# A change to a kernel

A Trainium2 kernel in raw Bass. Each change is traced through the code before it is run; then its result is given, and at the end why.

## The inputs

The reference program's inputs, by name, type and shape:

~~~text
x: float32 [2, 2048, 512]
ctx_768: float32 [2, 128, 384]
g_xattn: float32 [2]
g_ffn: float32 [2]
L0_xattn_Wq: float32 [512, 512]
L0_xattn_bq: float32 [512]
L0_xattn_Wkv: float32 [1024, 384]
L0_xattn_bkv: float32 [1024]
L0_xattn_Wo: float32 [512, 512]
L0_xattn_bo: float32 [512]
L0_ffn_w_router: float32 [512]
L0_ffn_W_qkv: float32 [1536, 512]
L0_ffn_W_out: float32 [512, 512]
L0_ffn_g1: float32 [512]
L0_ffn_g2: float32 [512]
L0_ffn_W1: float32 [1365, 512]
L0_ffn_W2: float32 [1365, 512]
L0_ffn_W3: float32 [512, 1365]
L1_xattn_Wq: float32 [512, 1024]
L1_xattn_Wk: float32 [384, 1024]
L1_xattn_Wv: float32 [384, 1024]
L1_xattn_Wo: float32 [1024, 512]
L1_xattn_bo: float32 [512]
L1_ffn_w1: float32 [2048, 512]
L1_ffn_conv_w: float32 [2048, 1, 3]
L1_ffn_conv_b: float32 [2048]
L1_ffn_w2: float32 [512, 2048]
~~~

## The kernel

This version passes the check below. Parts that the changes do not touch are left out, as marked.

~~~python
from contextlib import ExitStack, contextmanager
import numpy as np
import concourse.bass as bass
from concourse import mybir
ALU = mybir.AluOpType
ACT = mybir.ActivationFunctionType
AX = mybir.AxisListType
F32 = mybir.dt.float32
F32R = mybir.dt.float32r
BF16 = mybir.dt.bfloat16
I8 = mybir.dt.int8
I32 = mybir.dt.int32
P = 128
NB = 2
S = 2048
D = 512
KD = D // P
CTX = 128
DC = 384
KC = DC // P
H = 16
TILE = 512
# ... lines 23 to 25 left out
HG = 4
GROUPS = H // HG
CAP = 256
HALVES = CAP // P
SEL = NB * CAP
# ... lines 31 to 33 left out
MC = DH2 // P
# ... lines 35 to 42 left out
    def sem(name):
        handles.append(nc.alloc_semaphore(name=prefix + name))
        return handles[-1]
# ... lines 46 to 48 left out
def need(eng, sem, value):
    if not (isinstance(value, int) and value <= 0):
        eng.wait_ge(sem, value)
# ... lines 52 to 71 left out
def constants(nc, ctx, io):
    c = {}
    def sb(name, shape, dt):
        c[name] = ctx.enter_context(nc.sbuf_tensor(name, shape, dt))
        return c[name]
    ident, identb = sb("ident", [P, P], F32), sb("identb", [P, P], BF16)
    ones = sb("ones", [P, P], F32)
    pick = sb("pick", [P, HG, P], BF16)
    half = sb("minus_half", [P, SUB], F32)
    graw, gates = sb("gates_raw", [P, 4], F32), sb("gates", [P, 4], F32)
    made, loaded = ctx.enter_context(nc.semaphore("const_made")), ctx.enter_context(nc.semaphore("gates_loaded"))
# ... lines 83 to 85 left out
        def _(sp):
            for n, name in enumerate(("g_xattn", "g_ffn")):
                sp.dma_start(graw[:, 2 * n:2 * n + 2],
                             io[name].rearrange("(a n) -> a n", a=1).to_broadcast([P, 2])).then_inc(loaded, 16)
# ... lines 90 to 106 left out
        def _(act):
            act.wait_ge(loaded, 32)
            act.activation(gates[:, :], graw[:, :], ACT.Tanh).then_inc(tanhs, 1)
    return c
def context_tensors(nc, ctx, L):
    sb = lambda n, s, d: ctx.enter_context(nc.sbuf_tensor(L["name"] + n, s, d))
    kh, kl = (sb(n, [P, L["inner"] // P, NB, CTX], F32R) for n in ("k_high", "k_low"))
    return kh, kl, sb("V", [P, NB, L["inner"]], F32)
class ContextStage:
    def __init__(self, nc, ctx, sem, io, L, kept_tensors, banks, side=None):
        sb = lambda n, s: ctx.enter_context(nc.sbuf_tensor(L["name"] + n, s, F32, side=side))
        inner, MT = L["inner"], L["inner"] // P
        self.io, self.L, self.banks = io, L, banks
        self.kh, self.kl, self.V = kept_tensors
        self.cT, self.wk, self.wv = sb("ctxT", [P, KC, NB * CTX]), sb("wk", [P, KC, inner]), sb("wv", [P, KC, inner])
        self.kT = sb("kT", [P, MT, NB, CTX])
        if L["bias"]:
            self.bk, self.bv = sb("bk", [P, MT]), sb("bv", [P, inner])
        self.loaded, self.made, self.kept_k, self.kept_v, self.high, self.low = (
            sem("kv_" + n) for n in ("loaded", "made", "kept_k", "kept_v", "high", "low"))
# ... lines 127 to 129 left out
        rows = lambda x: x.rearrange("(k p) n -> p k n", p=P)
        io, L = self.io, self.L
# ... lines 132 to 173 left out
    def keep_v(self, act, parts=None):
# ... lines 175 to 183 left out
NC = S // P
def chosen_tensors(nc, ctx):
    sb = lambda n, s, d=F32: ctx.enter_context(nc.sbuf_tensor("S_" + n, s, d, side="right"))
# ... lines 187 to 193 left out
def narrow_attention(nc, io, cst, L, chosen):
    dh, inner = L["dh"], L["inner"]
    QT = inner // P
    name = L["name"]
    scale = float(dh) ** -0.5
# ... lines 199 to 202 left out
    with stage_semaphores(nc, name) as sem, ExitStack() as ctx, ExitStack() as main:
        sb = lambda n, s, d=F32: main.enter_context(nc.sbuf_tensor(name + n, s, d))
# ... lines 205 to 219 left out
        kh, kl, V = context_tensors(nc, main, L)
        wqh, wql = sb("wq_high", [P, KD, inner], F32R), sb("wq_low", [P, KD, inner], F32R)
        bq, bo = sb("bq", [P, QT]), sb("bo", [P, D])
        X = sb("x", [P, SUB, D])
        xt = [sb(f"xT{i}", [P, KD, P]) for i in range(2)]
        xh, xl = sb("xT_high", [P, KD, TILE], F32R), sb("xT_low", [P, KD, TILE], F32R)
        qh, ql = sb("q_high", [P, QT, TILE], F32R), sb("q_low", [P, QT, TILE], F32R)
        oT = [sb("oT0", [P, QT, TILE]), oT_last]
        wq = oT_last[:, :, :].rearrange("p q n -> p (q n)").rearrange("p (k n) -> p k n", k=KD)
        pr = sb("probs", [P, HG, TILE])
        rz = sb("rz", [P, TILE])
        stats, mv = sb("stats", [P, SUB, BN]), sb("mv", [P, SUB, 2])
        var, rstd = sb("var", [P, SUB]), sb("rstd", [P, SUB])
        mx = sb("mx", [P, SUB, HG])
        m2 = sb("m2", [P, SUB, P], BF16)
        mT = sb("mT", [P, TILE], BF16)
# ... lines 236 to 244 left out
        OB = ctx.enter_context(nc.psum_tensor(name + "OB", [P, TILE], F32))
        ZB = ctx.enter_context(nc.psum_tensor(name + "ZB", [P, TILE], F32))
# ... lines 247 to 252 left out
        w_in, b_in, k_in = sem("w_in"), sem("b_in"), sem("rank_consts_in")
# ... lines 254 to 256 left out
        wo_ok, bo_ok, m2z = sem("wo_scaled"), sem("bo_scaled"), sem("m2_zeroed")
# ... lines 258 to 260 left out
        m_mm, m_mx, m_hi, m_lo, m_tr, m_te = (sem(n) for n in (
            "m_scores", "m_max", "m_hi", "m_lo", "m_transposed", "mT_ready"))
        s_mm, s_ex = sem("s_made"), sem("probs_ready")
        z_mm, pv, z_r, o_ok = sem("z_made"), sem("pv_made"), sem("rz_ready"), sem("oT_ready")
# ... lines 265 to 272 left out
        part, ranked, hots, found, id_kept, id_ok = (sem(n) for n in (
# ... lines 274 to 320 left out
        def normalise(act, s):
            q = chunk_at(s, ROUTE)
            if q is not None:
# ... lines 324 to 328 left out
                act.activation(N2[n % 2][:, c, :], R[n % 2][:, c, :], ACT.Identity, bias=shift[:, c:c + 1],
                               scale=rstd2[:, c:c + 1]).then_inc(p_xn, 1)
        def add_gated(act, s):
            q = chunk_at(s, ROUTE)
            if q is not None:
                (n, c), k = divmod(q, SUB), q + 1
                act.wait_ge(p_sh, 3 * k)
                act.wait_ge(p_xn, k)
                act.wait_ge(p_st, k)
                act.activation(R[n % 2][:, c, :], R[n % 2][:, c, :], ACT.Identity, bias=offset[:, c:c + 1],
                               scale=gain[:, c:c + 1]).then_inc(p_done, 1)
# ... lines 340 to 445 left out
        def choose(dve, s):
            for b in range(NB):
                cols, end = slice(b * NC, (b + 1) * NC), NC * (b + 1)
# ... lines 449 to 474 left out
        block = main.enter_context(nc.Block())
        @block.sync
        def _(sp):
            rows = lambda x: x.rearrange("(k p) n -> p k n", p=P)
# ... lines 479 to 503 left out
        def _(pool):
# ... lines 505 to 510 left out
            def low_x(n, c):
                pool.wait_ge(x_hi, SUB * n + c + 1)
                pool.tensor_tensor(xl[:, :, c * P:(c + 1) * P], xt[c % 2][:, :, :], xh[:, :, c * P:(c + 1) * P].bitcast(F32),
                                   ALU.subtract).then_inc(x_lo, 1)
# ... lines 515 to 543 left out
        def _(act):
            def keep_xT(n, c):
                act.wait_ge(x_tr, SUB * n + c + 1)
                need(act, x_lo, SUB * n + c - 1)
                act.activation(xt[c % 2][:, :, :], TX[:, :, :], ACT.Copy).then_inc(x_te, 1)
# ... lines 549 to 551 left out
                act.activation(xh[:, :, c * P:(c + 1) * P], xt[c % 2][:, :, :], ACT.Copy).then_inc(x_hi, 1)
            def keep_mT(k):
                act.wait_ge(m_tr, k + 1)
                act.activation(mT[:, :], mps, ACT.Copy).then_inc(m_te, 1)
            def keep_q(n, m, bank=PJ):
                act.wait_ge(q_mm, QT * n + m + 1)
                act.activation(qh[:, m, :], bank[:, :], ACT.Identity, bias=bq[:, m:m + 1]).then_inc(q_hi, 1)
            def guess_rz(k):
                need(act, o_ok, k - 1)
                act.wait_ge(z_mm, k)
                act.activation(rz[:, :], ZB[:, :], ACT.Ln).then_inc(z_ln, 1)
                act.wait_ge(z_ln, k)
                act.activation(rz[:, :], rz[:, :], ACT.Exp, scale=-1.0).then_inc(z_ex, 1)
# ... lines 565 to 567 left out
            act.wait_ge(w_in, 32)
            for k in range(KD):
                act.activation(wqh[:, k, :], wq[:, k, :], ACT.Copy).then_inc(wq_hi, 1)
# ... lines 571 to 577 left out
            for k in range(QT):
                act.activation(wo[:, k, :], wo[:, k, :], ACT.Copy, scale=tg).then_inc(wo_ok, 1)
            keep_mT(0)
            for s in range(SLOTS):
                n, j = divmod(s, GROUPS)
                last = n == STEPS - 1
                for g in range(HG):
                    act.wait_ge(s_mm, HG * s + g + 1)
                    act.activation(pr[:, g, :], SC[:, g, :], ACT.Exp, scale=scale).then_inc(s_ex, 1)
                if not last:
                    keep_q(n + 1, j)
                guess_rz(s + 1)
                normalise(act, s)
                turn_x = j == GROUPS - 1 and n + 2 < STEPS
                if turn_x:
                    keep_xT(n + 2, 0)
                    keep_xT(n + 2, 1)
                if s + 1 < SLOTS:
                    keep_mT(s + 1)
# ... lines 597 to 606 stand in the diff
            def transpose_x(n, c):
                pe.wait_ge(ln_x, SUB * n + c + 1)
                need(pe, x_te, SUB * n + c)
                if c == 0:
                    need(pe, fin, SUB * (n - 3) + SUB - 1)
                for k in range(KD):
                    mm = pe.transpose(TX[:, k, :], X[:, c, k * P:(k + 1) * P], ident[:, :])
                mm.then_inc(x_tr, 1)
            def project_q(n, m, bank=PJ, banks=1):
                pe.wait_ge(x_hi, SUB * (n + 1))
                pe.wait_ge(x_lo, SUB * (n + 1))
                need(pe, q_ev, QT * n + m + 1 - banks)
                for k in range(KD):
                    for w, x in ((wqh, xh), (wql, xh), (wqh, xl)):
                        mm = pe.matmul(bank[:, :], w[:, k, m * P:(m + 1) * P], x[:, k, :],
                                       start=k == 0 and x is xh and w is wqh, stop=k == KD - 1 and x is xl)
                mm.then_inc(q_mm, 1)
            def scores_for_max(s):
                n, j = divmod(s, GROUPS)
                pe.wait_ge(q_ev, s + 1)
                for c in range(SUB):
                    toks = slice(c * P, (c + 1) * P)
                    for g, f in heads_of():
                        mm = pe.matmul(SC[:, g, toks], qh[f, j, toks], kh[f, j, n // LAPS, :], start=True, stop=True)
                mm.then_inc(m_mm, 1)
            def turn_maxima(k):
                pe.wait_ge(m_lo, k + 1)
                for c in range(SUB):
                    mm = pe.transpose(mps[:, c * P:(c + 1) * P], m2[:, c, :], cst["identb"][:, :])
                mm.then_inc(m_tr, 1)
            def weigh(s):
                n, j = divmod(s, GROUPS)
                for g in range(HG):
                    v = (HG * j + g) * dh
                    mm = pe.matmul(OB[g * PV:(g + 1) * PV, :], V[:, n // LAPS, v:v + PV], pr[:, g, :],
                                   start=True, stop=True)
                mm.then_inc(pv, 1)
            def rank_free(s):
                need(pe, row_kept, s - ROW + 1)
                need(pe, sum_kept, sum(summed_at(i) is not None for i in range(s + 1)))
# ... lines 647 to 657 left out
            pe.wait_ge(stage.low, 1)
            scores_for_max(0)
            turn_maxima(0)
            for s in range(SLOTS):
# ... lines 662 to 664 left out
                pe.wait_ge(m_te, s + 1)
# ... lines 666 to 669 left out
                for g, f in heads_of():
                    pe.matmul(SC[:, g, :], cst["pick"][f, g, :], mT[f, :], start=False, stop=True).then_inc(s_mm, 1)
# ... lines 672 to 675 left out
                pe.wait_ge(s_ex, HG * (s + 1))
# ... lines 677 to 712 left out
        def _(dve):
# ... lines 714 to 743 left out
            def maxima(k):
                dve.wait_ge(m_mm, k + 1)
                dve.tensor_reduce(mx[:, :, :], SC[:, :, :].rearrange("p g (c x) -> p c g x", x=CTX),
                                  AX.X, ALU.max).then_inc(m_mx, 1)
                dve.wait_ge(m_mx, k + 1)
                need(dve, m_tr, k)
                m = by_slot(m2[:, :, :])
                dve.tensor_copy(m[:, :, :, 0], mx[:, :, :]).then_inc(m_hi, 1)
                dve.wait_ge(m_hi, k + 1)
                dve.tensor_tensor(m[:, :, :, 1], mx[:, :, :], m[:, :, :, 0], ALU.subtract).then_inc(m_lo, 1)
            def divide(s):
                dve.wait_ge(pv, s + 1)
                dve.tensor_tensor(oT[s // GROUPS % 2][:, s % GROUPS, :], OB[:, :], rz[:, :], ALU.mult).then_inc(o_ok, 1)
# ... lines 757 to 791 left out
                def _(sp):
                    stage.load(sp)
                    prefetch(sp)
                    for n in (STEPS - 2, STEPS - 1):
                        store(sp, n)
                    for par in range(2):
                        sp.wait_ge(stored[par], 32 * LAPS)
                @block.gpsimd
                def _(pool):
                    for c in range(SUB):
                        post_scales(pool, STEPS - 1, c)
                    gather(pool, 1)
                    pool.wait_ge(chosen["got"], 16 * 2 * NB * HALVES)
# ... lines 805 to 835 left out
                def _(dve):
                    for s in range(SLOTS, VIRTUAL):
                        add_out(dve, s)
                        score(dve, s)
                        compare(dve, s)
                        choose(dve, s)
                    stage.low_k(dve)
        spare_banks = [SC[:, HG - 1, :], TXF, PJ[:, :]]
        yield finish, spare_banks
def wide_attention(nc, io, cst, L, context=None):
    dh, inner = L["dh"], L["inner"]
    QT = inner // P
# ... lines 848 to 850 left out
    scale = float(dh) ** -0.5
    tg = cst["gates"][:, L["gate"]:L["gate"] + 1]
    with stage_semaphores(nc, name) as sem, ExitStack() as ctx:
        sb = lambda n, s, d=F32: ctx.enter_context(nc.sbuf_tensor(name + n, s, d))
        kh, kl, V = context or context_tensors(nc, ctx, L)
        RING, OT = 2 * QG, QT // QG
# ... lines 857 to 859 left out
        X = sb("x", [P, SUB, D])
# ... lines 861 to 863 left out
        qh, ql = sb("q_high", [P, RING, TILE], F32R), sb("q_low", [P, RING, TILE], F32R)
# ... lines 865 to 868 left out
        oT = sb("oT", [P, 2, 2, OT, TILE], F32R)
        oh, ol = [oT[:, i, 0, :, :] for i in range(2)], [oT[:, i, 1, :, :] for i in range(2)]
        of = sb("o", [P, TILE]) if QG == 1 else None
        pr = sb("probs", [P, HG, TILE])
        rz = sb("rz", [P, TILE])
        stats, mv = sb("stats", [P, SUB, BN]), sb("mv", [P, SUB, 2])
        var, rstd = sb("var", [P, SUB]), sb("rstd", [P, SUB])
        mx = sb("mx", [P, SUB, HG])
        m2 = sb("m2", [P, SUB, P], BF16)
        mT = sb("mT", [P, TILE], BF16)
# ... lines 879 to 899 left out
        OB = ctx.enter_context(nc.psum_tensor(name + "OB", [P, TILE], F32))
        ZB = ctx.enter_context(nc.psum_tensor(name + "ZB", [P, TILE], F32))
# ... lines 902 to 905 left out
        w_in, b_in = sem("w_in"), sem("b_in")
# ... lines 907 to 910 left out
        wo_sc, wo_hi, wo_lo, bo_ok, m2z = (sem(n) for n in ("wo_scaled", "wo_high", "wo_low", "bo_scaled", "m2_zeroed"))
# ... lines 912 to 914 left out
        m_mm, m_mx, m_hi, m_lo, m_tr, m_te = (sem(n) for n in (
            "m_scores", "m_max", "m_hi", "m_lo", "m_transposed", "mT_ready"))
        s_mm, s_ex = sem("s_made"), sem("probs_ready")
        z_mm, pv, z_r = sem("z_made"), sem("pv_made"), sem("rz_ready")
        o_ok, o_hi, o_lo = sem("o_divided"), sem("oT_high"), sem("oT_low")
# ... lines 920 to 943 left out
        block = ctx.enter_context(nc.Block())
# ... lines 945 to 1075 left out
            def keep_mT(k):
                act.wait_ge(m_tr, k + 1)
                act.activation(mT[:, :], mps, ACT.Copy).then_inc(m_te, 1)
# ... lines 1079 to 1156 left out
        def _(pe):
# ... lines 1158 to 1182 left out
            def scores_for_max(n, par, j):
                pe.wait_ge(q_ev, QT * n + QG * (j + 1))
                for t in range(QG):
                    i = QG * j + t
                    for c in range(SUB):
                        toks = slice(c * P, (c + 1) * P)
                        for g, f in heads_of(t):
                            mm = pe.matmul(SC[:, g, toks], qh[f, i % RING, toks], kh[f, i, par, :], start=True, stop=True)
                mm.then_inc(m_mm, 1)
            def turn_maxima(k):
                pe.wait_ge(m_lo, k + 1)
                for c in range(SUB):
                    mm = pe.transpose(mps[:, c * P:(c + 1) * P], m2[:, c, :], cst["identb"][:, :])
                mm.then_inc(m_tr, 1)
            def weigh(n, par, j, t):
                if t:
                    pe.wait_ge(o_lo, QT * n + QG * j + t)
                elif QG > 1:
                    need(pe, o_lo, QT * n + QG * j)
                for g in range(HG):
                    v = (HG * j + g) * dh + t * PV
                    mm = pe.matmul(OB[g * PV:(g + 1) * PV, :], V[:, par, v:v + PV], pr[:, g, :],
                                   start=True, stop=True)
                mm.then_inc(pv, 1)
# ... lines 1207 to 1218 left out
            def step(lap, par):
                n = 2 * lap + par
                first = isinstance(lap, int) and n == 0
                last = is_last(lap, par, 1)
                for j in range(GROUPS):
# ... lines 1224 to 1235 left out
                    units = [] if first and j < 2 or first and QG == 1 else out_units(lap, par, j)
# ... lines 1237 to 1306 left out
        def _(dve):
# ... lines 1308 to 1388 left out
            def maxima(k):
                dve.wait_ge(m_mm, k + 1)
                dve.tensor_reduce(mx[:, :, :], SC[:, :, :].rearrange("p g (c x) -> p c g x", x=CTX),
                                  AX.X, ALU.max).then_inc(m_mx, 1)
                dve.wait_ge(m_mx, k + 1)
                need(dve, m_tr, k)
                m = by_slot(m2[:, :, :])
                dve.tensor_copy(m[:, :, :, :, 0], by_head(mx[:, :, :])).then_inc(m_hi, 1)
                dve.wait_ge(m_hi, k + 1)
                dve.tensor_tensor(m[:, :, :, :, 1], by_head(mx[:, :, :]), m[:, :, :, :, 0], ALU.subtract).then_inc(m_lo, 1)
            def divide(n, par, j, t):
                dve.wait_ge(pv, QT * n + QG * j + t + 1)
                if QG == 1 and j == 0:
                    need(dve, w_mm, UNITS * (n - 1))
                if QG > 1 and t == 0 and j % 2 == 0:
                    need(dve, w_mm, UNITS * n - SUB if j == 0 else UNITS * n)
                if QG == 1:
                    need(dve, o_lo, QT * n + j)
                dve.tensor_tensor(of[:, :] if QG == 1 else OB[:, :], OB[:, :], rz[:, :], ALU.mult).then_inc(o_ok, 1)
# ... lines 1408 to 1420 left out
            def step(lap, par):
                n = 2 * lap + par
                first = isinstance(lap, int) and n == 0
# ... lines 1424 to 1468 left out
def layout(a):
    a = {k: np.asarray(v) for k, v in a.items()}
    c = np.ascontiguousarray
    kv = a["L0_xattn_Wkv"].reshape(H, 2, 32, DC)
# ... lines 1473 to 1487 left out
WP = 16
WH = WP // 2
WW = DH2 * D // P // WH
def weight_buffers(nc, ctx, sem, mean):
    sb = lambda n, s, d=F32: ctx.enter_context(nc.sbuf_tensor("W_" + n, s, d))
    return {"raw": [sb(f"raw{i}", [P, WW]) for i in range(2)], "whole": [sb(f"whole{i}", [P, WW], BF16) for i in range(2)],
            "tot": sb("tot", [P, WP]), "sums": sb("sums", [P, 2]), "inv": sb("inv", [P, 2]), "mean": mean,
            "magic": sb("magic", [P, 1]),
            "loaded": [sem(f"w_loaded{i}") for i in range(2)], "stored": [sem(f"w_stored{i}") for i in range(2)],
            **{n: sem("w_" + n) for n in ("summed", "spread", "folded", "means", "inverse", "rounded", "capped",
                                          "ready", "magic_ok")}}
def load_piece(sp, io, wb, i):
    w, j = wb["raw"][i % 2][:, :], i % WH
    if i < WH:
        parts = DH2 // WW
# ... lines 1503 to 1508 left out
def measure_piece(act, wb, i):
    act.wait_ge(wb["loaded"][i % 2], 16 * (i // 2 + 1))
    need(act, wb["summed"], i - 1)
    act.activation(wb["whole"][i % 2][:, :], wb["raw"][i % 2][:, :], ACT.Abs, accum_out=wb["tot"][:, i:i + 1])\
       .then_inc(wb["summed"], 1)
def weight_means(dve, wb, spread):
    dve.wait_ge(wb["spread"], 1)
    dve.tensor_reduce(wb["sums"][:, :], spread.rearrange("p (w q) -> p w q", w=2), AX.X, ALU.add)\
# ... lines 1517 to 1521 left out
    dve.reciprocal(wb["inv"][:, :], wb["mean"][:, :]).then_inc(wb["inverse"], 1)
def round_piece(act, wb, i):
    act.wait_ge(wb["loaded"][i % 2], 16 * (WH + i // 2 + 1))
    act.activation(wb["raw"][i % 2][:, :], wb["raw"][i % 2][:, :], ACT.Identity, bias=wb["magic"][:, :],
                   scale=wb["inv"][:, i // WH:i // WH + 1]).then_inc(wb["rounded"], 1)
def cap_piece(dve, wb, i):
    raw = wb["raw"][i % 2][:, :]
    dve.wait_ge(wb["rounded"], i + 1)
    dve.tensor_scalar(raw, raw, ROUND, 1.0, ALU.subtract, ALU.min).then_inc(wb["capped"], 1)
    dve.wait_ge(wb["capped"], i + 1)
    if i >= 2:
        dve.wait_ge(wb["stored"][i % 2], 16 * (i // 2))
    dve.tensor_scalar(wb["whole"][i % 2][:, :], raw, -1.0, None, ALU.max).then_inc(wb["ready"], 1)
def store_piece(sp, io, wb, i):
    sp.wait_ge(wb["ready"], i + 1)
    sp.dma_start(io["w1b_d" if i < WH else "w2b_d"][:, i % WH * WW:(i % WH + 1) * WW], wb["whole"][i % 2][:, :])\
      .then_inc(wb["stored"][i % 2], 16)
def choice_layer(nc, io, cst, context, mean, chosen, narrow, finish, banks):
    NS = NB * HALVES
    HD = D // H
    QT = D // P
    scale = float(HD) ** -0.5
    tgf = cst["gates"][:, 2:3]
# ... lines 1545 to 1551 stand in the diff
        def prefetch(sp):
            rows = lambda x: x.rearrange("(k p) n -> p k n", p=P)
            for n, g in enumerate(("g1", "g2")):
                sp.dma_start(gf[:, n, :], io[g].rearrange("(a n) -> a n", a=1).to_broadcast([P, D])).then_inc(w_in, 16)
            sp.dma_start(maskf[:, :, :], io["c_masks"]).then_inc(w_in, 16)
            sp.dma_start(wqkv[:, :, :], rows(io["WqkvT"])).then_inc(w_in, 16)
            sp.dma_start(wout[:, :, :], rows(io["WoutT"])).then_inc(later_in, 16)
        with ExitStack() as early:
# ... lines 1560 to 1567 stand in the diff
        wb = weight_buffers(nc, ctx, sem, mean)
        def norm_dve(dve, x, g, tag, stat, ve, sc, out):
            for n in range(NS):
                dve.tensor_tensor_reduce(hn[:, n, :], x[:, n, :], x[:, n, :], 1.0, 0.0, ALU.mult, ALU.add,
                                         ss[:, n:n + 1]).then_inc(stat, 1)
            dve.wait_ge(stat, NS)
            dve.tensor_scalar(ss[:, :], ss[:, :], 1.0 / D, RMS_EPS, ALU.mult, ALU.add).then_inc(ve, 1)
            dve.wait_ge(sc, 1)
            for n in range(NS):
                dve.scalar_tensor_tensor(out=hn[:, n, :], in0=x[:, n, :], scalar=rs[:, n:n + 1], in1=gf[:, g, :],
                                         op0=ALU.mult, op1=ALU.mult).then_inc(out, 1)
        def norm_pool(pool, ve, sc):
            pool.wait_ge(ve, 1)
            pool.tensor_tensor(rs[:, :], ss[:, :], cst["minus_half"][:, 0:NS], ALU.pow).then_inc(sc, 1)
        def transpose_pe(pe, out, turned):
            pe.wait_ge(out, NS)
            for k in range(KD):
# ... lines 1585 to 1656 stand in the diff
                for i in range(WP):
# ... lines 1658 to 1767 stand in the diff
        stat, ve, sc, out, turned, kept = (sem("3" + n) for n in ("stat", "var", "rstd", "normed", "turned", "hT"))
        with nc.Block() as block:
            @block.sync
            def _(sp):
                full = (MF - 1) * P
                sp.dma_start(w3[:, 0:MF - 1, :], io["W3T"][0:full, :].rearrange("(k p) n -> p k n", p=P))\
                  .then_inc(w3_in, 16)
                sp.dma_start(w3[0:DFF - full, MF - 1, :], io["W3T"][full:DFF, :]).then_inc(w3_in, 16)
                for i in range(2):
                    load_piece(sp, io, wb, i)
            @block.tensor
            def _(pe):
                pe.matmul(PS[:, 0, 0:WP], cst["ones"][:, :], wb["tot"][:, :], start=True, stop=True)\
                  .then_inc(wb["spread"], 1)
                pe.wait_ge(later_in, 48)
                for n in range(NS):
                    for k in range(KD):
                        mm = pe.matmul(PS[:, 4 + n, :], hT[:, k, n * P:(n + 1) * P], wout[:, k, :],
                                       start=k == 0, stop=k == KD - 1)
                    mm.then_inc(made, 1)
                transpose_pe(pe, out, turned)
            @block.vector
            def _(dve):
                weight_means(dve, wb, PS[:, 0, 0:WP])
                for n in range(NS):
                    dve.wait_ge(made, n + 1)
                    dve.tensor_tensor(xs[:, n, :], PS[:, 4 + n, :], xs[:, n, :], ALU.add).then_inc(added, 1)
                    dve.scalar_tensor_tensor(out=base[:, n, :], in0=PS[:, 4 + n, :], scalar=tgf, in1=base[:, n, :],
                                             op0=ALU.mult, op1=ALU.add).then_inc(based, 1)
                dve.wait_ge(added, NS)
                norm_dve(dve, xs, 1, "3", stat, ve, sc, out)
            @block.gpsimd
            def _(pool):
                norm_pool(pool, ve, sc)
                pool.memset(wb["magic"][:, :], ROUND).then_inc(wb["magic_ok"], 1)
            @block.scalar
            def _(act):
                for k in range(KD):
                    act.wait_ge(turned, k + 1)
                    act.activation(hT[:, k, :], PS[:, k, :], ACT.Copy).then_inc(kept, 1)
        made1, made2, silu, gated, made3, summed, put = (sem("4" + n) for n in (
            "gate_made", "up_made", "silu", "gated", "down_made", "summed", "scattered"))
        with ExitStack() as c4:
            sg = c4.enter_context(nc.sbuf_tensor("C_silu", [P, 2, SEL], F32))
            with nc.Block() as block:
                @block.sync
                def _(sp):
                    for i in range(WP):
                        store_piece(sp, io, wb, i)
                        if i + 2 < WP:
                            load_piece(sp, io, wb, i + 2)
                    for i in range(2):
                        sp.wait_ge(wb["stored"][i], 16 * WP // 2)
# ... lines 1821 to 1840 left out
                def _(act):
                    for m in range(MF):
                        w = min(P, DFF - m * P)
                        act.wait_ge(made1, m + 1)
                        if m >= 2:
                            act.wait_ge(gated, m - 1)
                        act.activation(sg[0:w, m % 2, :], PS[0:w, m % 2, :], ACT.Silu).then_inc(silu, 1)
                        for i in range(m * WP // MF, (m + 1) * WP // MF):
                            round_piece(act, wb, i)
# ... lines 1850 to 1864 left out
                def _(pool):
                    for n in range(NS):
                        pool.wait_ge(summed, n + 1)
                        pool.indirect_dma_start(io["x1_d"], bass.IndirectOffsetOnAxis(ap=idx[:, n:n + 1], axis=0),
                                                base[:, n, :], None).then_inc(put, 16)
                    pool.wait_ge(put, 16 * NS)
# ... lines 1871 to 1881 left out
def ternary_layer(nc, io, cst, mean):
    tg = cst["gates"][:, 3:4]
    with stage_semaphores(nc, "E_") as sem, ExitStack() as ctx:
        sb = lambda n, s, d=F32: ctx.enter_context(nc.sbuf_tensor("E_" + n, s, d))
# ... lines 1886 to 1893 left out
        rsq, rsh, hh = sb("rs_q", [2 * STEPS, 1]), sb("rs_halo", [P, 2 * STEPS]), sb("hh", [P, MC, 2 * STEPS])
# ... lines 1895 to 1917 left out
        sp_mm, q8, qb, o_mm, o_ok = sem("ru_spread"), sem("y_int8"), sem("y_bf16"), sem("out_made"), sem("out_added")
# ... lines 1919 to 1926 left out
        block = ctx.enter_context(nc.Block())
# ... lines 1928 to 1971 left out
        def _(pe):
            identb, ident = cst["identb"], cst["ident"]
# ... lines 1974 to 2072 left out
        def _(act):
# ... lines 2074 to 2076 left out
            def to_bf16(n, c):
                act.wait_ge(q8, SUB * n + c + 1)
                need(act, o_mm, SUB * (n - 1) + c + 1)
                toks = slice(c * P, (c + 1) * P)
                act.activation(yb[:, :, toks], y8[:, :, toks], ACT.Copy).then_inc(qb, 1)
            def products(n, p):
# ... lines 2083 to 2085 left out
                act.activation(U[i % 2][:, 1, :], hs[i % NBUF][:, 1, 1:TILE + 1], ACT.Copy,
                               scale=cw[:, 2 * p + 1, 1:2]).then_inc(co, 1)
# ... lines 2088 to 2090 left out
                act.activation(Y[n % 2][:, 2 * p, :], hs[i % NBUF][:, 0, 0:TILE], ACT.Copy,
                               scale=cw[:, 2 * p, 0:1]).then_inc(tl, 1)
# ... lines 2093 to 2201 left out
        cst = constants(nc, ctx, io)
# ... lines 2203 to 2205 left out
        finish, banks = narrow.enter_context(narrow_attention(nc, io, cst, LAYER0, chosen))
# ... lines 2207 to 2216 left out
    arrays, io = {}, {}
# ... lines 2218 to 2220 left out
        io[name] = nc.dram_tensor(f"in_{name}", a.shape, mybir.dt.from_np(a.dtype), kind="ExternalInput").ap()
# ... lines 2222 to 2224 left out
        io[name] = nc.dram_tensor(name, shape, dt, kind="Internal").ap()
# ... lines 2226 to 2229 left out
~~~

## The check

Each version is built for the chip and then run in the instruction-level simulator with its race detector on. The run must end, and the outputs must be finite and agree with the reference within bounds. A version can fail by a data race, a semaphore race, a deadlock, NaN or inf, wrong values, a read of memory that it has not written, or a refusal by the build. The simulator fills memory that was never written with NaN and refuses most reads of bytes that still belong to an earlier tile.

## Change 1, to the kernel above

~~~diff
--- before.py
+++ after.py
@@ -597,10 +597,10 @@
                 keep_row(act, s)
                 keep_sums(act, s)
                 keep_found(act, s)
-                add_gated(act, s)
                 if turn_x:
                     keep_xT(n + 2, 2)
                     keep_xT(n + 2, 3)
+                add_gated(act, s)
         @block.tensor
         def _(pe):
             ident = cst["ident"]
@@ -1545,7 +1545,9 @@
     with stage_semaphores(nc, "C_") as sem, ExitStack() as ctx:
         sb = lambda n, s, d=F32: ctx.enter_context(nc.sbuf_tensor("C_" + n, s, d))
         idx, xs, base = (chosen[n] for n in ("idx", "xs", "base"))
-        wqkv, wout = sb("wqkv", [P, KD, 3 * D]), sb("wout", [P, KD, D])
+        with ExitStack() as raw:
+            wqkv = raw.enter_context(nc.sbuf_tensor("C_wqkv", [P, KD, 3 * D], F32))
+        wl, wout = sb("wqkv_low", [P, KD, 3 * D], F32R), sb("wout", [P, KD, D])
         gf = sb("g_rows", [P, 2, D])
         maskf, mask = sb("maskf", [P, 2, P]), sb("mask", [P, 2, P], BF16)
         w_in, later_in = sem("weights_in"), sem("later_weights_in")
@@ -1560,8 +1562,13 @@
             stage = ContextStage(nc, early, sem, io, LAYER1, context, banks)
             finish(stage, prefetch)
         narrow.close()
+        with ExitStack() as split:
+            wh = split.enter_context(nc.sbuf_tensor("C_wqkv_high", [P, KD, 3 * D], F32R))
         w1, w2 = sb("w1", [P, KD, DFF]), sb("w2", [P, KD, DFF])
-        hn, hT = sb("hn", [P, NS, D]), sb("hT", [P, KD, SEL])
+        hn = sb("hn", [P, NS, D])
+        with ExitStack() as split:
+            hh = split.enter_context(nc.sbuf_tensor("C_hT_high", [P, KD, SEL], F32R))
+        hT = sb("hT", [P, KD, SEL])
         ss, rs = sb("ss", [P, NS]), sb("rs", [P, NS])
         PS = ctx.enter_context(nc.psum_tensor("C_PS", [P, 8, TILE], F32))
         w3_in = sem("w3_in")
@@ -1585,72 +1592,96 @@
                 for n in range(NS):
                     mm = pe.transpose(PS[:, k, n * P:(n + 1) * P], hn[:, n, k * P:(k + 1) * P], cst["ident"][:, :])
                 mm.then_inc(turned, 1)
-        stat, ve, sc, out, turned, kept = (sem("1" + n) for n in ("stat", "var", "rstd", "normed", "turned", "hT"))
-        made, ev, q_low, kz_zero = sem("qkv_made"), sem("qkv_kept"), sem("q_low"), sem("kz_zeroed")
+        stat, ve, sc, out, turned, h_hi, h_lo = (sem("1" + n) for n in (
+            "stat", "var", "rstd", "normed", "turned", "hT_high", "hT_low"))
+        made, ev, low, w_hi, w_lo = (sem("qkv_" + n) for n in ("made", "kept", "low", "w_high", "w_low"))
         attn = ctx.enter_context(ExitStack())
         sb2 = lambda n, s, d=F32: attn.enter_context(nc.sbuf_tensor("C_" + n, s, d))
-        qh, ql = sb2("q_high", [P, QT, SEL], F32R), sb2("q_low", [P, QT, SEL], F32R)
-        kv = sb2("kv", [P, 2 * QT, SEL])
-        kT, V = kv[:, 0:QT, :], kv[:, QT:2 * QT, :]
-        kzh, kzl = ([sb2(f"kz_{n}{i}", [P, HG, CAP], F32R) for i in range(2)] for n in ("high", "low"))
+        qkh, qkl = sb2("qk_high", [P, 2 * QT, SEL], F32R), sb2("qk_low", [P, 2 * QT, SEL], F32R)
+        V = sb2("v", [P, NS, D])
+        with ExitStack() as split:
+            hl = split.enter_context(nc.sbuf_tensor("C_hT_low", [P, KD, SEL], F32R))
+        parts = [(slice(0, KD), slice(m * P, (m + 1) * P)) for m in range(2 * QT)]
+        parts += [(slice(k, k + 1), slice(2 * D, 3 * D)) for k in range(KD)]
+        parts_after = lambda n: [n + 2] if n + 2 < 2 * QT else range(2 * n - 4, 2 * n - 2) if n < 2 * QT else ()
+        parts_for = lambda n: n + 1 if n < 2 * QT else len(parts)
         with nc.Block() as block:
-            @block.sync
-            def _(sp):
-                for w, n in ((w1, "W1T"), (w2, "W2T")):
-                    sp.dma_start(w[:, :, :], io[n].rearrange("(k p) n -> p k n", p=P)).then_inc(later_in, 16)
             @block.vector
             def _(dve):
+                def low_w(i):
+                    k, cols = parts[i]
+                    dve.wait_ge(w_hi, i + 1)
+                    dve.tensor_tensor(wl[:, k, cols], wqkv[:, k, cols], wh[:, k, cols].bitcast(F32), ALU.subtract)\
+                       .then_inc(w_lo, 1)
+                def low_qk(n):
+                    dve.wait_ge(ev, n + 1)
+                    dve.tensor_tensor(qkl[:, n, :], PS[:, n % 8, :], qkh[:, n, :].bitcast(F32), ALU.subtract)\
+                       .then_inc(low, 1)
                 dve.wait_ge(w_in, 16 * 4)
                 norm_dve(dve, xs, 0, "1", stat, ve, sc, out)
+                for i in range(2):
+                    low_w(i)
                 dve.tensor_copy(mask[:, :, :], maskf[:, :, :]).then_inc(ve, 1)
-                for n in range(QT):
-                    dve.wait_ge(ev, n + 1)
-                    dve.tensor_tensor(ql[:, n, :], PS[:, n, :], qh[:, n, :].bitcast(F32), ALU.subtract)\
-                       .then_inc(q_low, 1)
+                for k in range(KD):
+                    dve.wait_ge(h_hi, k + 1)
+                    dve.tensor_tensor(hl[:, k, :], PS[:, k, :], hh[:, k, :].bitcast(F32), ALU.subtract).then_inc(h_lo, 1)
+                for n in range(2 * QT):
+                    for i in parts_after(n):
+                        low_w(i)
+                    low_qk(n)
             @block.gpsimd
             def _(pool):
                 norm_pool(pool, ve, sc)
-                for part in (*kzh, *kzl):
-                    pool.memset(part[:, :, :].bitcast(F32), 0.0).then_inc(kz_zero, 1)
             @block.tensor
             def _(pe):
                 pe.wait_ge(w_in, 16 * 4)
                 transpose_pe(pe, out, turned)
                 for n in range(3 * QT):
-                    pe.wait_ge(kept, KD)
+                    pe.wait_ge(h_lo, KD)
+                    pe.wait_ge(w_lo, parts_for(n))
                     if n >= 8:
                         pe.wait_ge(ev, n - 7)
-                        pe.wait_ge(q_low, min(n - 7, QT))
+                        pe.wait_ge(low, n - 7)
+                    c = n - 2 * QT
+                    cols = slice(n * P, (n + 1) * P) if c < 0 else slice(2 * D, 3 * D)
                     for k in range(KD):
-                        if n < 2 * QT:
-                            mm = pe.matmul(PS[:, n % 8, :], wqkv[:, k, n * P:(n + 1) * P], hT[:, k, :],
-                                           start=k == 0, stop=k == KD - 1)
-                        else:
-                            c = n - 2 * QT
-                            mm = pe.matmul(PS[:, n % 8, :], hT[:, k, c * P:(c + 1) * P], wqkv[:, k, 2 * D:3 * D],
-                                           start=k == 0, stop=k == KD - 1)
+                        for t, (w, h) in enumerate(((wh[:, k, cols], hh), (wl[:, k, cols], hh), (wh[:, k, cols], hl))):
+                            x = h[:, k, :] if c < 0 else h[:, k, c * P:(c + 1) * P]
+                            w, x = (w, x) if c < 0 else (x, w)
+                            mm = pe.matmul(PS[:, n % 8, :], w, x, start=(k, t) == (0, 0), stop=(k, t) == (KD - 1, 2))
                     mm.then_inc(made, 1)
             @block.scalar
             def _(act):
+                def high_w(i):
+                    k, cols = parts[i]
+                    act.activation(wh[:, k, cols], wqkv[:, k, cols], ACT.Copy).then_inc(w_hi, 1)
+                act.wait_ge(w_in, 16 * 4)
+                for i in range(2):
+                    high_w(i)
                 for k in range(KD):
                     act.wait_ge(turned, k + 1)
-                    act.activation(hT[:, k, :], PS[:, k, :], ACT.Copy).then_inc(kept, 1)
+                    act.activation(hh[:, k, :], PS[:, k, :], ACT.Copy).then_inc(h_hi, 1)
                 for n in range(3 * QT):
+                    for i in parts_after(n):
+                        high_w(i)
                     act.wait_ge(made, n + 1)
-                    out = qh[:, n, :] if n < QT else kv[:, n - QT, :]
-                    act.activation(out, PS[:, n % 8, :], ACT.Copy).then_inc(ev, 1)
+                    act.activation(qkh[:, n, :] if n < 2 * QT else V[:, n - 2 * QT, :], PS[:, n % 8, :], ACT.Copy)\
+                       .then_inc(ev, 1)
         units = [(b, j) for b in range(NB) for j in range(QT)]
         W = CAP + P
         oT = hT
         mx, m2 = sb2("mx", [P, HALVES, HG]), sb2("m2", [P, HALVES, P], BF16)
-        mT, pr, rz = sb2("mT", [P, CAP], BF16), sb2("pr", [P, HG, W]), sb2("rz", [P, CAP])
-        names = ("kz_high", "kz_low", "m_scores", "m_max", "m_hi", "m_lo", "m_turned", "mT_ready", "s_made", "probs",
-                 "pv", "rz", "oT", "m2_zeroed")
-        kz_h, kz_l, m_mm, m_mx, m_hi, m_lo, m_tr, m_te, s_mm, s_ex, pv, z_r, o_ok, m2z = (sem("2" + n) for n in names)
-        OB, ZB, MB = PS[:, 4, 0:CAP], PS[:, 4, CAP:2 * CAP], 5
+        mT, rz = sb2("mT", [P, CAP], BF16), sb2("rz", [P, CAP])
+        pr = [sb2(f"pr{i}", [P, HG, W]) for i in range(2)]
+        names = ("m_scores", "m_max", "m_hi", "m_lo", "m_turned", "mT_ready", "s_made", "probs", "pv", "rz", "oT", "m2_zeroed")
+        m_mm, m_mx, m_hi, m_lo, m_tr, m_te, s_mm, s_ex, pv, z_r, o_ok, m2z = (sem("2" + n) for n in names)
+        m_three = sem("2m_three_heads")
+        OB, ZB, MB, LAST = PS[:, HG, 0:CAP], PS[:, HG, CAP:2 * CAP], HG + 1, HG - 1
         mps = PS[:, MB, 0:CAP // 2].bitcast(BF16)
         up, lo = mask[:, 0, :], mask[:, 1, :]
         rows = lambda g: slice(g * HD, (g + 1) * HD)
+        keys = lambda k, g, j, b, h: k[rows(g), QT + j, b * CAP + h.start:b * CAP + h.stop]
+        first, second, both = slice(0, P), slice(P, CAP), slice(0, CAP)
         with nc.Block() as block:
             @block.sync
             def _(sp):
@@ -1658,110 +1689,122 @@
                     if i >= 2:
                         sp.wait_ge(wb["summed"], i - 1)
                     load_piece(sp, io, wb, i)
+                    if i == 3:
+                        for w, n in ((w1, "W1T"), (w2, "W2T")):
+                            sp.dma_start(w[:, :, :], io[n].rearrange("(k p) n -> p k n", p=P)).then_inc(later_in, 16)
             @block.tensor
             def _(pe):
                 identb = cst["identb"]
                 def scores_for_max(n):
                     b, j = units[n]
-                    q, k = qh[:, j, b * CAP:(b + 1) * CAP], kzh[n % 2]
-                    pe.wait_ge(kz_h, HG * (n + 1))
-                    pe.matmul(PS[:, MB, :].rearrange("p (g x) -> p g x", g=HG), q[:, 0:P], k[:, :, 0:P],
-                              start=True, stop=False)
-                    for g in range(HG):
-                        pe.matmul(PS[:, MB, g * P:(g + 1) * P], identb[:, :], up, start=False, stop=g == HG - 1)
-                    for i in range(2):
-                        pe.matmul(PS[:, MB + 1 + i, :], q[:, P:CAP], k[:, 2 * i:2 * i + 2, :].rearrange("p g x -> p (g x)"),
-                                  start=True, stop=False)
-                        for g in range(2):
-                            mm = pe.matmul(PS[:, MB + 1 + i, g * CAP + P:(g + 1) * CAP], identb[:, :], up,
-                                           start=False, stop=g == 1)
+                    asks = lambda g, h: qkh[rows(g), j, b * CAP + h.start:b * CAP + h.stop]
+                    def ask(g, bank, cols, asked, known, masked):
+                        pe.matmul(PS[:, MB + bank, cols], asks(g, asked), keys(qkh, g, j, b, known), start=True, stop=not masked)
+                    def hide(bank, cols):
+                        return pe.matmul(PS[:, MB + bank, cols], identb[:, :], up, start=False, stop=True)
+                    for g in range(LAST):
+                        ask(g, g, slice(0, P), first, first, True)
+                    for g in range(LAST):
+                        hide(g, slice(0, P))
+                    for g in range(LAST):
+                        ask(g, g, slice(P, W), second, both, True)
+                    for g in range(LAST):
+                        mm = hide(g, slice(CAP, W))
+                    mm.then_inc(m_three, 1)
+                    pe.wait_ge(m_three, n + 1)
+                    for bank, (asked, known) in enumerate(((first, first), (second, first), (second, second))):
+                        ask(LAST, bank, slice(W, W + P), asked, known, bank != 1)
+                        if bank != 1:
+                            mm = hide(bank, slice(W, W + P))
                     mm.then_inc(m_mm, 1)
-                scores_for_max(0)
-                for n, (b, j) in enumerate(units):
-                    k = (kzh[n % 2], kzl[n % 2])
-                    toks = slice(b * CAP, (b + 1) * CAP)
-                    late = slice(b * CAP + P, (b + 1) * CAP)
+                def turn_maxima(n):
                     pe.wait_ge(m_lo, n + 1)
                     for h in range(HALVES):
                         mm = pe.transpose(mps[:, h * P:(h + 1) * P], m2[:, h, :], identb[:, :])
                     mm.then_inc(m_tr, 1)
+                def scores(n):
+                    b, j = units[n]
                     pe.wait_ge(m_te, n + 1)
-                    pe.wait_ge(kz_l, HG * (n + 1))
                     need(pe, s_ex, HG * n)
-                    for g in range(HG):
-                        for kp, qp, start in ((k[0], qh, True), (k[1], qh, False), (k[0], ql, False)):
-                            pe.matmul(PS[:, g, 0:CAP], kp[:, g, 0:P], qp[:, j, toks], start=start, stop=False)
-                        pe.matmul(PS[:, g, 0:CAP], cst["pick"][:, g, :], mT[:, :], start=False, stop=False)
-                        pe.matmul(PS[:, g, 0:P], identb[:, :], lo, start=False, stop=True)
-                        for kp, qp, start in ((k[0], qh, True), (k[1], qh, False), (k[0], ql, False)):
-                            pe.matmul(PS[:, g, CAP:W], kp[:, g, P:CAP], qp[:, j, late], start=start, stop=False)
-                        pe.matmul(PS[:, g, CAP:W], cst["pick"][:, g, :], mT[:, P:CAP], start=False, stop=False)
-                        pe.matmul(PS[:, g, CAP:W], identb[:, :], lo, start=False, stop=True).then_inc(s_mm, 1)
-                    if n + 1 < len(units):
-                        scores_for_max(n + 1)
+                    for cols, h, asked in ((slice(0, CAP), first, both), (slice(CAP, W), second, second)):
+                        for kp, qp, start in ((qkh, qkh, True), (qkl, qkh, False), (qkh, qkl, False)):
+                            for g in range(HG):
+                                pe.matmul(PS[:, g, cols], keys(kp, g, j, b, h),
+                                          qp[rows(g), j, b * CAP + asked.start:b * CAP + asked.stop], start=start, stop=False)
+                        for g in range(HG):
+                            pe.matmul(PS[:, g, cols], cst["pick"][rows(g), g, :], mT[rows(g), asked], start=False, stop=False)
+                        for g in range(HG):
+                            mm = pe.matmul(PS[:, g, cols.start:cols.start + P], identb[:, :], lo, start=False, stop=True)
+                            if h is second:
+                                mm.then_inc(s_mm, 1)
+                def weigh(n):
+                    b, j = units[n]
                     pe.wait_ge(s_ex, HG * (n + 1))
                     need(pe, o_ok, n)
+                    p = pr[n % 2]
                     for out, lhs in ((ZB, lambda f, h: cst["ones"][:, 0:HD]), (OB, lambda f, h: V[:, b * HALVES + h, f])):
                         for g in range(HG):
                             f = slice((j * HG + g) * HD, (j * HG + g + 1) * HD)
-                            pe.matmul(out[rows(g), :], lhs(f, 0), pr[:, g, 0:CAP], start=True, stop=True)
-                            mm = pe.matmul(out[rows(g), P:CAP], lhs(f, 1), pr[:, g, CAP:W], start=False, stop=True,
+                            pe.matmul(out[rows(g), :], lhs(f, 0), p[:, g, 0:CAP], start=True, stop=True)
+                            mm = pe.matmul(out[rows(g), P:CAP], lhs(f, 1), p[:, g, CAP:W], start=False, stop=True,
                                            skip_group_check=True)
                     mm.then_inc(pv, 1)
+                scores_for_max(0)
+                turn_maxima(0)
+                for n in range(len(units)):
+                    scores(n)
+                    if n + 1 < len(units):
+                        scores_for_max(n + 1)
+                    if n:
+                        weigh(n - 1)
+                    if n + 1 < len(units):
+                        turn_maxima(n + 1)
+                weigh(len(units) - 1)
             @block.scalar
             def _(act):
-                def split_k(n):
-                    b, j = units[n]
-                    for g in range(HG):
-                        act.activation(kzh[n % 2][rows(g), g, :], kT[rows(g), j, b * CAP:(b + 1) * CAP], ACT.Copy)\
-                           .then_inc(kz_h, 1)
-                split_k(0)
-                split_k(1)
-                for n in range(len(units)):
+                def keep_mT(n):
                     act.wait_ge(m_tr, n + 1)
                     act.activation(mT[:, :], mps, ACT.Copy).then_inc(m_te, 1)
+                keep_mT(0)
+                for n in range(len(units)):
                     for g in range(HG):
                         act.wait_ge(s_mm, HG * n + g + 1)
-                        need(act, pv, n)
-                        act.activation(pr[:, g, :], PS[:, g, 0:W], ACT.Exp, scale=scale).then_inc(s_ex, 1)
-                    if n + 2 < len(units):
-                        split_k(n + 2)
-                    for i in range(n * WP // len(units), (n + 1) * WP // len(units)):
+                        need(act, pv, n - 1)
+                        act.activation(pr[n % 2][:, g, :], PS[:, g, 0:W], ACT.Exp, scale=scale).then_inc(s_ex, 1)
+                    for i in range(2 * n, 2 * n + 2):
+                        if i % 2 and n + 1 < len(units):
+                            keep_mT(n + 1)
                         measure_piece(act, wb, i)
-            @block.gpsimd
-            def _(pool):
-                for n, (b, j) in enumerate(units):
-                    if n >= 2:
-                        pool.wait_ge(s_mm, HG * (n - 1))
-                    for g in range(HG):
-                        pool.wait_ge(kz_h, HG * n + g + 1)
-                        need(pool, kz_l, HG * n + g)
-                        pool.tensor_tensor(kzl[n % 2][rows(g), g, :], kT[rows(g), j, b * CAP:(b + 1) * CAP],
-                                           kzh[n % 2][rows(g), g, :].bitcast(F32), ALU.subtract).then_inc(kz_l, 1)
             @block.vector
             def _(dve):
                 def maxima(n):
                     dve.wait_ge(m_mm, n + 1)
-                    dve.tensor_reduce(mx[:, 0, :], PS[:, MB, :].rearrange("p (g x) -> p g x", g=HG), AX.X, ALU.max)\
-                       .then_inc(m_mx, 1)
-                    dve.tensor_reduce(mx[:, 1, :], PS[:, MB + 1:MB + 3, :].rearrange("p i (g x) -> p (i g) x", x=CAP),
-                                      AX.X, ALU.max).then_inc(m_mx, 1)
-                    dve.wait_ge(m_mx, 2 * n + 2)
+                    banks = PS[:, MB:MB + LAST, :]
+                    dve.tensor_reduce(mx[:, 0, 0:LAST], banks[:, :, 0:P], AX.X, ALU.max).then_inc(m_mx, 1)
+                    dve.tensor_reduce(mx[:, 1, 0:LAST], banks[:, :, P:W], AX.X, ALU.max).then_inc(m_mx, 1)
+                    dve.tensor_reduce(mx[:, 0, LAST:HG], banks[:, 0, W:W + P], AX.X, ALU.max).then_inc(m_mx, 1)
+                    dve.tensor_reduce(mx[:, 1, LAST:HG], banks[:, 1:LAST, W:W + P], AX.XY, ALU.max).then_inc(m_mx, 1)
+                    dve.wait_ge(m_mx, 4 * (n + 1))
                     need(dve, m_tr, n)
                     d = m2[:, :, :].rearrange("p h (g x) -> p h g x", g=HG)
                     dve.tensor_copy(d[:, :, :, 0], mx[:, :, :]).then_inc(m_hi, 1)
                     dve.wait_ge(m_hi, n + 1)
                     dve.tensor_tensor(d[:, :, :, 1], mx[:, :, :], d[:, :, :, 0], ALU.subtract).then_inc(m_lo, 1)
-                dve.memset(m2[:, :, :], 0.0).then_inc(m2z, 1)
-                dve.wait_ge(m2z, 1)
-                maxima(0)
-                for n, (b, j) in enumerate(units):
-                    if n + 1 < len(units):
-                        maxima(n + 1)
+                def divide(n):
+                    b, j = units[n]
                     dve.wait_ge(pv, n + 1)
                     dve.reciprocal(rz[:, :], ZB).then_inc(z_r, 1)
                     dve.wait_ge(z_r, n + 1)
                     dve.tensor_tensor(oT[:, j, b * CAP:(b + 1) * CAP], OB, rz[:, :], ALU.mult).then_inc(o_ok, 1)
+                dve.memset(m2[:, :, :], 0.0).then_inc(m2z, 1)
+                dve.wait_ge(m2z, 1)
+                maxima(0)
+                for n in range(len(units)):
+                    if n + 1 < len(units):
+                        maxima(n + 1)
+                    if n:
+                        divide(n - 1)
+                divide(len(units) - 1)
         attn.close()
         w3, gT = sb("w3", [P, MF, D]), sb("gated_rows", [P, MF, SEL])
         made, added, based = sem("o_made"), sem("o_added"), sem("o_based")
~~~

### Trace

1. Hunks in order.
   - Act loop of narrow attention: `add_gated(act, s)` moves behind `keep_xT(n + 2, 2)` and `(n + 2, 3)`.
   - `wqkv` is allocated and closed at once, and `wl` (`wqkv_low`, F32R) follows it.
   - `wh` sits under `w1`/`w2`, and `hh` sits under `hT`.
   - Projection block: split operands, new semaphores `h_hi, h_lo, w_hi, w_lo, low`, outputs `qkh, qkl, V`. `hl` lies under later small tensors. The W1/W2 loads leave it.
   - Attention block: zero-padded keys go and 32-row operands come. `pr` is doubled, `m_three` is added, the Pool work is removed, the max layout in banks 5 to 7 changes, and weigh/divide run one unit late.

2. Can moving `add_gated` close a cycle? It waits `p_sh`, `p_xn`, `p_st`. `p_xn` comes from `normalise`, still earlier on the same queue. `keep_xT(.., 2)` waits `x_tr` and `x_lo`. `transpose_x` waits `ln_x`, `x_te` and `fin` (the last at c == 0 only). None of these names `p_done`. The order of Pool and SP, where `p_done` is awaited, is left out, so this stays a small open risk.

3. Does `wl` overlay `wqkv` exactly? Both are 4·1536·4 = 24576 bytes per partition, and one closes before the other opens. A stack allocator gives the same base. `low_w` then computes `wl = wqkv - wh` in place, element on element. Act's read of the same bytes comes first through `dve.wait_ge(w_hi, i + 1)`. Parts are disjoint, so no later part loses its raw data. DVE has waited for `w_in` 64 (g1, g2, masks, wqkv), so the load has landed.

4. `parts` holds 8 column parts and 4 V parts, 12 in all. Act makes 0 and 1, then n=0 gives part 2, n=5 gives 7, n=6 gives 8 and 9, n=7 gives 10 and 11. DVE walks the same order. PE needs `parts_for`: n=0 needs 1, n=7 needs 8, n=8 needs 12. Part 7 is made in trip 5, before Act waits for `made` 6. Parts 10 and 11 come before Act waits for `made` 8. PE's n=8 wait therefore depends only on earlier products, so nothing is circular.

5. PSUM in that block. `hl` k is read from bank k after `h_hi` k+1, while Act is on bank k+1. PE starts bank 0 only after `h_lo` 4. At n=8 it reuses bank 0 after `ev` 1 and `low` 1; at n=11, bank 3 after 4 and 4. The n=4..7 banks hold nothing older. Flags: start at (0,0), stop at (3,2), twelve products into one bank. V products swap operands: `hh` slice 128 columns stationary, `wh` 512 columns moving. That is legal, and DVE takes only one PSUM input.

6. Do the overlays survive? `wh` is read only in the projection block, and the W1/W2 DMAs are issued at i == 3 of the next one. `later_in` still reaches 48 with wout. `hh` is dead before `divide` writes `oT = hT`. `hl` ends before `mx`, `m2`, `mT` and the rest are written. Each crossing is at a Block boundary.

7. Space: formerly 16 + 16 + 16 KiB plus a 6 KiB `pr`. Now 16 + 16 + 8 plus two `pr` of 6 KiB, with `hl` at 8 KiB before them. The peak does not rise. `wh` (24 KiB) is gone before `w1` and `w2`.

8. Row tiles. The Trainium skill's PSUM page says two row tiles may not access one bank at once. In `scores`, head g stays on rows 32g and bank g, so concurrent heads use banks 0 to 3. `hide` and `lo` products use all 128 rows, and the tensor-engine page says matmuls complete in program order. In `scores_for_max`, heads 0, 1, 2 use banks 5, 6, 7. Head 3 then enters all three banks, which would meet other row tiles. `pe.wait_ge(m_three, n + 1)` closes that. The reverse meeting, head 0 of the next unit after head 3, lies behind `m_lo`, which follows `m_mm`.

9. Do the start flags wipe live sums? In bank 5, columns 0:128 are asked and hidden before `slice(P, W)` starts. Only bits are cleared, and the finished data remains. Head 3 at 384:512 starts last. For bank 1, `bank != 1` gives stop=True with no mask (second queries, first keys, fully visible). `hide(g, slice(CAP, W))` masks columns 256:384, the second keys' diagonal. The values match the old masks.

10. Maxima. `banks[:, :, 0:P]` gives three first-half maxima and `P:W` gives three second-half maxima. Bank 5 at 384:512 gives head 3's first half, and banks 6 and 7 reduced over XY give its second. Four increments per unit match `4 * (n + 1)`. Every column read was written.

11. `pick[rows(g), g, :]` against `mT[rows(g), asked]`: m2 gives each head 32 columns, so its maximum's two parts transpose into rows 32g and 32g+1. The narrow stage uses the same partial form `pick[f, g, :]`. The other rows are dropped, and they contributed nothing to head g.

12. Waits, n=0: PE `scores(0)` after `m_te` 1, `scores_for_max(1)`, `turn_maxima(1)` after `m_lo` 2. Act: exps, piece 0, `keep_mT(1)` after `m_tr` 2, piece 1. DVE: `maxima(1)` after `m_mm` 2.
    - Middle, n=3: `scores(3)` needs `m_te` 4 and `s_ex` 12. `weigh(2)` needs `s_ex` 12 and `o_ok` 2, from `divide(1)` in DVE trip 2.
    - Last: `weigh(7)` needs `s_ex` 32 and `o_ok` 7; `divide(7)` needs `pv` 8. No cycle appears.

13. Reuse. `pr[n % 2]` is rewritten after `pv >= n - 1`, so `weigh(n-2)` is done. `mT` is rewritten after `m_tr` n+2, and Act has already seen all of `s_mm` for n. Bank 5 is rewritten by `scores_for_max(n+1)` after `m_te` n+1. Bank 4 waits on `o_ok`. Pieces 2n and 2n+1 over 8 units cover 16, and the loader's wait on `summed` i-1 is met in order.

14. Names: `kept`, `kz_*`, `kT` and `q_low` go together with their waits. `kept` is remade in the third block. Semaphores grow by about three, with no total printed.

15. The forecast leans to a pass. The riskiest new access is head 3 writing banks that other row tiles just used, closed by `pe.wait_ge(m_three, n + 1)`. Next is the in-place `wl`, closed by the `w_hi` wait. What remains open is the hidden slot order around `add_gated`, and the allocator's reuse of a closed tensor's bytes.

Verdict before the run: it passes the check (chance of passing: 82 in 100).

### Result

The version passed the check. It also gave the right result on a Trainium2 chip.

## Why change 1 passed

A near version failed with a data race:

~~~text
PsumBankConflict: PSUM bank conflict (core 0): DVE READ(C_PS) and the earlier PE WRITE(C_PS) both use PSUM bank 6, partitions 0-31, and nothing orders them: the earlier instruction is PE instruction #2731 and engine DVE is only synchronized with PE instructions through #2730.
Prior Instruction I-6696 :  PE Matmult wait:S[C_2probs]>=4 out=[dt.float32@C_PS_set+3456:[[4096, 32], [1, 128]]] in=[dt.float32@C_pr0_set:[[1536, 128], [1, 128]], dt.float32@ones_set:[[128, 128], [1, 32]]] start_tensor_calc=True stop_tensor_calc=True tile_size=(128, 32) tile_position=(0, 0) 
[cut]
~~~

From that version to this one (the hunks that bear on the fault; one other is left out):

~~~diff
--- before.py
+++ after.py
@@ -1676,7 +1676,6 @@
         names = ("m_scores", "m_max", "m_hi", "m_lo", "m_turned", "mT_ready", "s_made", "probs", "pv", "rz", "oT", "m2_zeroed")
         m_mm, m_mx, m_hi, m_lo, m_tr, m_te, s_mm, s_ex, pv, z_r, o_ok, m2z = (sem("2" + n) for n in names)
-        MB = HG
-        spare = PS[:, MB:MB + HG, W:W + P]
-        OB, ZB = spare[:, 0:HALVES, :], spare[:, HALVES:HG, :]
+        m_three = sem("2m_three_heads")
+        OB, ZB, MB, LAST = PS[:, HG, 0:CAP], PS[:, HG, CAP:2 * CAP], HG + 1, HG - 1
         mps = PS[:, MB, 0:CAP // 2].bitcast(BF16)
         up, lo = mask[:, 0, :], mask[:, 1, :]
@@ -1700,12 +1699,22 @@
                     b, j = units[n]
                     asks = lambda g, h: qkh[rows(g), j, b * CAP + h.start:b * CAP + h.stop]
-                    for g in range(HG):
-                        pe.matmul(PS[:, MB + g, 0:P], asks(g, first), keys(qkh, g, j, b, first), start=True, stop=False)
-                    for g in range(HG):
-                        pe.matmul(PS[:, MB + g, 0:P], identb[:, :], up, start=False, stop=True)
-                    for g in range(HG):
-                        pe.matmul(PS[:, MB + g, P:W], asks(g, second), keys(qkh, g, j, b, both), start=True, stop=False)
-                    for g in range(HG):
-                        mm = pe.matmul(PS[:, MB + g, CAP:W], identb[:, :], up, start=False, stop=True)
+                    def ask(g, bank, cols, asked, known, masked):
+                        pe.matmul(PS[:, MB + bank, cols], asks(g, asked), keys(qkh, g, j, b, known), start=True, stop=not masked)
+                    def hide(bank, cols):
+                        return pe.matmul(PS[:, MB + bank, cols], identb[:, :], up, start=False, stop=True)
+                    for g in range(LAST):
+                        ask(g, g, slice(0, P), first, first, True)
+                    for g in range(LAST):
+                        hide(g, slice(0, P))
+                    for g in range(LAST):
+                        ask(g, g, slice(P, W), second, both, True)
+                    for g in range(LAST):
+                        mm = hide(g, slice(CAP, W))
+                    mm.then_inc(m_three, 1)
+                    pe.wait_ge(m_three, n + 1)
+                    for bank, (asked, known) in enumerate(((first, first), (second, first), (second, second))):
+                        ask(LAST, bank, slice(W, W + P), asked, known, bank != 1)
+                        if bank != 1:
+                            mm = hide(bank, slice(W, W + P))
                     mm.then_inc(m_mm, 1)
                 def turn_maxima(n):
@@ -1735,10 +1744,9 @@
                     p = pr[n % 2]
                     for out, lhs in ((ZB, lambda f, h: cst["ones"][:, 0:HD]), (OB, lambda f, h: V[:, b * HALVES + h, f])):
-                        f = [slice((j * HG + g) * HD, (j * HG + g + 1) * HD) for g in range(HG)]
                         for g in range(HG):
-                            pe.matmul(out[rows(g), 0, :], lhs(f[g], 0), p[:, g, 0:P], start=True, stop=True)
-                        for g in range(HG):
-                            pe.matmul(out[rows(g), 1, :], lhs(f[g], 0), p[:, g, P:CAP], start=True, stop=False)
-                            mm = pe.matmul(out[rows(g), 1, :], lhs(f[g], 1), p[:, g, CAP:W], start=False, stop=True)
+                            f = slice((j * HG + g) * HD, (j * HG + g + 1) * HD)
+                            pe.matmul(out[rows(g), :], lhs(f, 0), p[:, g, 0:CAP], start=True, stop=True)
+                            mm = pe.matmul(out[rows(g), P:CAP], lhs(f, 1), p[:, g, CAP:W], start=False, stop=True,
+                                           skip_group_check=True)
                     mm.then_inc(pv, 1)
                 scores_for_max(0)
@@ -1772,7 +1780,10 @@
                 def maxima(n):
                     dve.wait_ge(m_mm, n + 1)
-                    dve.tensor_reduce(mx[:, 0, :], PS[:, MB:MB + HG, 0:P], AX.X, ALU.max).then_inc(m_mx, 1)
-                    dve.tensor_reduce(mx[:, 1, :], PS[:, MB:MB + HG, P:W], AX.X, ALU.max).then_inc(m_mx, 1)
-                    dve.wait_ge(m_mx, 2 * n + 2)
+                    banks = PS[:, MB:MB + LAST, :]
+                    dve.tensor_reduce(mx[:, 0, 0:LAST], banks[:, :, 0:P], AX.X, ALU.max).then_inc(m_mx, 1)
+                    dve.tensor_reduce(mx[:, 1, 0:LAST], banks[:, :, P:W], AX.X, ALU.max).then_inc(m_mx, 1)
+                    dve.tensor_reduce(mx[:, 0, LAST:HG], banks[:, 0, W:W + P], AX.X, ALU.max).then_inc(m_mx, 1)
+                    dve.tensor_reduce(mx[:, 1, LAST:HG], banks[:, 1:LAST, W:W + P], AX.XY, ALU.max).then_inc(m_mx, 1)
+                    dve.wait_ge(m_mx, 4 * (n + 1))
                     need(dve, m_tr, n)
                     d = m2[:, :, :].rearrange("p h (g x) -> p h g x", g=HG)
~~~

The easiest break is PSUM bank sharing in the attention block. PE issues `scores_for_max(n + 1)` and then `weigh(n - 1)`, while DVE runs `maxima(n + 1)`, whose first wait is only `m_mm`. `weigh` must therefore avoid every bank that `maxima` reads.

The near version set `MB = HG`. `maxima` read banks 4 to 7, and `ZB` took columns 384:512 of banks 6 and 7. The message shows this: offset 3456 is 6·512 + 384, the operand is `ones`, and the wait `C_2probs>=4` fits `weigh(0)`. DVE is synchronized through PE #2730, and the write is #2731. The reader is likely `maxima(2)`; the message names no line. Disjoint columns do not help. The PSUM page forbids two engines in one bank and quadrant at once, and the checker applies the same rule.

Here `OB, ZB, MB, LAST = PS[:, HG, 0:CAP], PS[:, HG, CAP:2 * CAP], HG + 1, HG - 1` puts both outputs in bank 4, and `maxima` reads banks 5 to 7. Bank 4 alternates through `pv` and `o_ok`. Fitting four heads into three banks makes head 3 reuse other row tiles' banks; `pe.wait_ge(m_three, n + 1)` orders that. A version without that wait is not run.

The trace in hindsight. The forecast was right. Steps 8, 10 and 13 carry it: row tiles are ordered by `m_three`, maxima read banks 5 to 7, and bank 4 waits on `o_ok`. No step joins the last two into the point the near version broke: `weigh` runs unordered beside `maxima` and is safe only by bank separation.

Step 14 is false: "Semaphores grow by about three". The projection block goes from 10 to 12. The attention block goes from 14 to 12, plus `m_three`, making 13. The net growth is one.

Step 2 rests on left-out slot code, and step 3 on the allocator reusing a closed tensor's bytes. The pass settles both doubts for this version.

To carry over. When matmul outputs move into spare columns of PSUM, list by bank and quadrant what the other engines may be reading at that point in the schedule; disjoint columns of one bank still conflict. If packing makes different row tiles of one tiling mode share a bank and quadrant, find the wait or the explicit drain between them.
